# Layer-norm of the node features and its transposes spread over the weight-product schedule, with four feature tiles held in the late part of the count buffer

A Trainium2 kernel in raw Bass, reviewed for correctness before it was run.

## The reference

~~~python
import numpy as np
import jax
import jax.numpy as jnp
def _softmax(x, axis=-1):
    return jax.nn.softmax(x, axis=axis)
def _gelu(x):
    return jax.nn.gelu(x, approximate=True)
def _silu(x):
    return jax.nn.silu(x)
def _sigmoid(x):
    return jax.nn.sigmoid(x)
def _layernorm(x, axis=-1, eps=1e-05):
    m = jnp.mean(x, axis=axis, keepdims=True)
    v = jnp.var(x, axis=axis, keepdims=True)
    return (x - m) / jnp.sqrt(v + eps)
def _scatter_add(tgt, idx, src, axis=0):
    return tgt.at[idx].add(src)
def _segment_sum(src, seg, n):
    return jax.ops.segment_sum(src, seg, n)
kernel_name = 'mk_gnn_ffn_d1_gnn_r8_6b59af'
def setup_inputs(seed: int=0):
    np.random.seed(seed)
    _w = jnp.asarray
    def _rec_inputs():
        import jax
        import jax.numpy as jnp
        _gk = jax.random.key(seed)
        x = -0.0002928 + 1 * jax.random.normal(jax.random.fold_in(_gk, 1), (1250, 512), jnp.float32)
        src = jax.random.randint(jax.random.fold_in(_gk, 2), (20000,), 0, 1250, jnp.int32)
        dst = jax.random.randint(jax.random.fold_in(_gk, 3), (20000,), 0, 1250, jnp.int32)
        _o = jnp.argsort(dst, stable=True)
        src = src[_o]
        dst = dst[_o]
        return (x, src, dst)
    x, src, dst = _rec_inputs()
    def _L0_gnn_setup():
        import jax, jax.numpy as jnp
        import numpy as np
        N, IN_DIM, OUT_DIM, H = (1024, 512, 512, 4)
        E = 16384
        HC = H * OUT_DIM
        key = jax.random.key(seed)
        ks = jax.random.split(key, 12)
        s = 1.0 / np.sqrt(IN_DIM)
        return {'x': jax.random.normal(ks[0], (N, IN_DIM), dtype=jnp.float32), 'edge_index': jax.random.randint(ks[1], (2, E), 0, N, dtype=jnp.int64), 'Wq': jax.random.normal(ks[2], (IN_DIM, HC), dtype=jnp.float32) * s, 'bq': jnp.zeros((HC,), dtype=jnp.float32), 'Wk': jax.random.normal(ks[3], (IN_DIM, HC), dtype=jnp.float32) * s, 'bk': jnp.zeros((HC,), dtype=jnp.float32), 'Wv': jax.random.normal(ks[4], (IN_DIM, HC), dtype=jnp.float32) * s, 'bv': jnp.zeros((HC,), dtype=jnp.float32), 'Wskip': jax.random.normal(ks[5], (IN_DIM, HC), dtype=jnp.float32) * s, 'bskip': jnp.zeros((HC,), dtype=jnp.float32), 'Wlin': jax.random.normal(ks[6], (HC, OUT_DIM), dtype=jnp.float32) / np.sqrt(HC), 'blin': jnp.zeros((OUT_DIM,), dtype=jnp.float32), 'gamma': jnp.ones((OUT_DIM,), dtype=jnp.float32), 'beta': jnp.zeros((OUT_DIM,), dtype=jnp.float32)}
    _L0_gnn_all = _L0_gnn_setup()
    _L0_gnn_in = {k: v for k, v in _L0_gnn_all.items() if k in ('Wq', 'bq', 'Wk', 'bk', 'Wv', 'bv', 'Wskip', 'bskip', 'Wlin', 'blin', 'gamma', 'beta')}
    del _L0_gnn_all
    def _L0_ffn_setup():
        import jax, jax.numpy as jnp
        import numpy as np
        MARK_AX = 0
        OP_AND = 1
        OP_OR = 2
        OP_XOR = 3
        ALU_LO = 16
        ALU_HI = 32
        AX_CARRY_LO = 48
        AX_CARRY_HI = 64
        OUTPUT_LO = 80
        OUTPUT_HI = 96
        NIB_A = 0
        NIB_B = 1
        OP_START = 16
        RESULT = 64
        GE_DIM = 160
        N_ROWS = 8
        B, S, D = (8, 512, 512)
        def _decode_nibble(x_bd, start):
            bits = x_bd[..., start:start + 16] > 0.5
            return jnp.argmax(bits, axis=-1).astype(x_bd.dtype)
        def _mlp2(x, w1, b1, w2, b2):
            h = jax.nn.relu(jnp.einsum('bsrd,de->bsre', x, w1) + b1)
            return jnp.einsum('bsrd,de->bsre', h, w2) + b2
        def _forward(x_bd, and_w1, and_b1, and_w2, and_b2, or_w1, or_b1, or_w2, or_b2, xor_w1, xor_b1, xor_w2, xor_b2):
            a_lo = _decode_nibble(x_bd, ALU_LO)
            a_hi = _decode_nibble(x_bd, ALU_HI)
            b_lo = _decode_nibble(x_bd, AX_CARRY_LO)
            b_hi = _decode_nibble(x_bd, AX_CARRY_HI)
            Bsz, Ssz, _ = x_bd.shape
            x_ge = jnp.zeros((Bsz, Ssz, N_ROWS, GE_DIM), x_bd.dtype)
            x_ge = x_ge.at[..., 0, NIB_A].set(a_lo).at[..., 1, NIB_A].set(a_hi)
            x_ge = x_ge.at[..., 0, NIB_B].set(b_lo).at[..., 1, NIB_B].set(b_hi)
            x_ge = x_ge.at[..., :, OP_START + 28].set(x_bd[..., OP_OR, None])
            x_ge = x_ge.at[..., :, OP_START + 29].set(x_bd[..., OP_XOR, None])
            x_ge = x_ge.at[..., :, OP_START + 30].set(x_bd[..., OP_AND, None])
            y_and = _mlp2(x_ge, and_w1, and_b1, and_w2, and_b2)
            y_or = _mlp2(x_ge, or_w1, or_b1, or_w2, or_b2)
            y_xor = _mlp2(x_ge, xor_w1, xor_b1, xor_w2, xor_b2)
            is_and = x_bd[..., OP_AND] > 0.5
            is_or = x_bd[..., OP_OR] > 0.5
            is_xor = x_bd[..., OP_XOR] > 0.5
            sel = jnp.where(is_and[..., None, None], y_and, jnp.where(is_or[..., None, None], y_or, y_xor))
            active = (x_bd[..., MARK_AX] >= 0.5) & (is_and | is_or | is_xor)
            res_lo = jnp.clip(jnp.round(sel[..., 0, RESULT]), 0, 15).astype(jnp.int32)
            res_hi = jnp.clip(jnp.round(sel[..., 1, RESULT]), 0, 15).astype(jnp.int32)
            amask = active.astype(x_bd.dtype)[..., None]
            add_lo = 2.0 * jax.nn.one_hot(res_lo, 16, dtype=x_bd.dtype) * amask
            add_hi = 2.0 * jax.nn.one_hot(res_hi, 16, dtype=x_bd.dtype) * amask
            out = x_bd.at[..., OUTPUT_LO:OUTPUT_LO + 16].add(add_lo)
            out = out.at[..., OUTPUT_HI:OUTPUT_HI + 16].add(add_hi)
            return out
        key = jax.random.key(seed)
        ks = jax.random.split(key, 7)
        inp = {'x_bd': jax.random.uniform(ks[0], (B, S, D), dtype=jnp.float32)}
        for i, op in enumerate(['and', 'or', 'xor']):
            inp[op + '_w1'] = jax.random.normal(ks[1 + 2 * i], (GE_DIM, GE_DIM), jnp.float32) * 0.08
            inp[op + '_b1'] = jnp.zeros((GE_DIM,), jnp.float32)
            inp[op + '_w2'] = jax.random.normal(ks[2 + 2 * i], (GE_DIM, GE_DIM), jnp.float32) * 0.08
            inp[op + '_b2'] = jnp.zeros((GE_DIM,), jnp.float32)
        return inp
    _L0_ffn_all = _L0_ffn_setup()
    _L0_ffn_in = {k: v for k, v in _L0_ffn_all.items() if k in ('and_w1', 'and_b1', 'and_w2', 'and_b2', 'or_w1', 'or_b1', 'or_w2', 'or_b2', 'xor_w1', 'xor_b1', 'xor_w2', 'xor_b2')}
    del _L0_ffn_all
    return {'x': x, 'src': src, 'dst': dst, 'L0_gnn_Wq': _L0_gnn_in['Wq'], 'L0_gnn_bq': _L0_gnn_in['bq'], 'L0_gnn_Wk': _L0_gnn_in['Wk'], 'L0_gnn_bk': _L0_gnn_in['bk'], 'L0_gnn_Wv': _L0_gnn_in['Wv'], 'L0_gnn_bv': _L0_gnn_in['bv'], 'L0_gnn_Wskip': _L0_gnn_in['Wskip'], 'L0_gnn_bskip': _L0_gnn_in['bskip'], 'L0_gnn_Wlin': _L0_gnn_in['Wlin'], 'L0_gnn_blin': _L0_gnn_in['blin'], 'L0_gnn_gamma': _L0_gnn_in['gamma'], 'L0_gnn_beta': _L0_gnn_in['beta'], 'L0_ffn_and_w1': _L0_ffn_in['and_w1'], 'L0_ffn_and_b1': _L0_ffn_in['and_b1'], 'L0_ffn_and_w2': _L0_ffn_in['and_w2'], 'L0_ffn_and_b2': _L0_ffn_in['and_b2'], 'L0_ffn_or_w1': _L0_ffn_in['or_w1'], 'L0_ffn_or_b1': _L0_ffn_in['or_b1'], 'L0_ffn_or_w2': _L0_ffn_in['or_w2'], 'L0_ffn_or_b2': _L0_ffn_in['or_b2'], 'L0_ffn_xor_w1': _L0_ffn_in['xor_w1'], 'L0_ffn_xor_b1': _L0_ffn_in['xor_b1'], 'L0_ffn_xor_w2': _L0_ffn_in['xor_w2'], 'L0_ffn_xor_b2': _L0_ffn_in['xor_b2']}
def reference(x, src, dst, L0_gnn_Wq, L0_gnn_bq, L0_gnn_Wk, L0_gnn_bk, L0_gnn_Wv, L0_gnn_bv, L0_gnn_Wskip, L0_gnn_bskip, L0_gnn_Wlin, L0_gnn_blin, L0_gnn_gamma, L0_gnn_beta, L0_ffn_and_w1, L0_ffn_and_b1, L0_ffn_and_w2, L0_ffn_and_b2, L0_ffn_or_w1, L0_ffn_or_b1, L0_ffn_or_w2, L0_ffn_or_b2, L0_ffn_xor_w1, L0_ffn_xor_b1, L0_ffn_xor_w2, L0_ffn_xor_b2):
    import jax
    import jax.numpy as jnp
    def _L0_gnn_ref(x, edge_index, Wq, bq, Wk, bk, Wv, bv, Wskip, bskip, Wlin, blin, gamma, beta):
        import jax, jax.numpy as jnp
        import numpy as np
        N, IN_DIM, OUT_DIM, H = (1024, 512, 512, 4)
        E = 16384
        HC = H * OUT_DIM
        n = x.shape[0]
        src, dst = (edge_index[0], edge_index[1])
        q = (x @ Wq + bq).reshape(n, H, OUT_DIM)
        k = (x @ Wk + bk).reshape(n, H, OUT_DIM)
        v = (x @ Wv + bv).reshape(n, H, OUT_DIM)
        alpha = jnp.einsum('ehc,ehc->eh', q[dst], k[src]) / np.sqrt(OUT_DIM)
        amax = jax.ops.segment_max(alpha, dst, num_segments=n)
        ex = jnp.exp(alpha - amax[dst])
        denom = jax.ops.segment_sum(ex, dst, num_segments=n)
        attn = ex / denom[dst]
        msg = attn[:, :, None] * v[src]
        agg = jax.ops.segment_sum(msg, dst, num_segments=n).reshape(n, HC)
        x_attn = agg + x @ Wskip + bskip
        x_lin = x_attn @ Wlin + blin
        h = x_lin + x_attn[:, :OUT_DIM]
        mu = jnp.mean(h, axis=-1, keepdims=True)
        var = jnp.mean((h - mu) ** 2, axis=-1, keepdims=True)
        return gamma * (h - mu) / jnp.sqrt(var + 1e-05) + beta
    def _L0_ffn_ref(x_bd, and_w1, and_b1, and_w2, and_b2, or_w1, or_b1, or_w2, or_b2, xor_w1, xor_b1, xor_w2, xor_b2):
        import jax, jax.numpy as jnp
        import numpy as np
        MARK_AX = 0
        OP_AND = 1
        OP_OR = 2
        OP_XOR = 3
        ALU_LO = 16
        ALU_HI = 32
        AX_CARRY_LO = 48
        AX_CARRY_HI = 64
        OUTPUT_LO = 80
        OUTPUT_HI = 96
        NIB_A = 0
        NIB_B = 1
        OP_START = 16
        RESULT = 64
        GE_DIM = 160
        N_ROWS = 8
        B, S, D = (8, 512, 512)
        def _decode_nibble(x_bd, start):
            bits = x_bd[..., start:start + 16] > 0.5
            return jnp.argmax(bits, axis=-1).astype(x_bd.dtype)
        def _mlp2(x, w1, b1, w2, b2):
            h = jax.nn.relu(jnp.einsum('bsrd,de->bsre', x, w1) + b1)
            return jnp.einsum('bsrd,de->bsre', h, w2) + b2
        def _forward(x_bd, and_w1, and_b1, and_w2, and_b2, or_w1, or_b1, or_w2, or_b2, xor_w1, xor_b1, xor_w2, xor_b2):
            a_lo = _decode_nibble(x_bd, ALU_LO)
            a_hi = _decode_nibble(x_bd, ALU_HI)
            b_lo = _decode_nibble(x_bd, AX_CARRY_LO)
            b_hi = _decode_nibble(x_bd, AX_CARRY_HI)
            Bsz, Ssz, _ = x_bd.shape
            x_ge = jnp.zeros((Bsz, Ssz, N_ROWS, GE_DIM), x_bd.dtype)
            x_ge = x_ge.at[..., 0, NIB_A].set(a_lo).at[..., 1, NIB_A].set(a_hi)
            x_ge = x_ge.at[..., 0, NIB_B].set(b_lo).at[..., 1, NIB_B].set(b_hi)
            x_ge = x_ge.at[..., :, OP_START + 28].set(x_bd[..., OP_OR, None])
            x_ge = x_ge.at[..., :, OP_START + 29].set(x_bd[..., OP_XOR, None])
            x_ge = x_ge.at[..., :, OP_START + 30].set(x_bd[..., OP_AND, None])
            y_and = _mlp2(x_ge, and_w1, and_b1, and_w2, and_b2)
            y_or = _mlp2(x_ge, or_w1, or_b1, or_w2, or_b2)
            y_xor = _mlp2(x_ge, xor_w1, xor_b1, xor_w2, xor_b2)
            is_and = x_bd[..., OP_AND] > 0.5
            is_or = x_bd[..., OP_OR] > 0.5
            is_xor = x_bd[..., OP_XOR] > 0.5
            sel = jnp.where(is_and[..., None, None], y_and, jnp.where(is_or[..., None, None], y_or, y_xor))
            active = (x_bd[..., MARK_AX] >= 0.5) & (is_and | is_or | is_xor)
            res_lo = jnp.clip(jnp.round(sel[..., 0, RESULT]), 0, 15).astype(jnp.int32)
            res_hi = jnp.clip(jnp.round(sel[..., 1, RESULT]), 0, 15).astype(jnp.int32)
            amask = active.astype(x_bd.dtype)[..., None]
            add_lo = 2.0 * jax.nn.one_hot(res_lo, 16, dtype=x_bd.dtype) * amask
            add_hi = 2.0 * jax.nn.one_hot(res_hi, 16, dtype=x_bd.dtype) * amask
            out = x_bd.at[..., OUTPUT_LO:OUTPUT_LO + 16].add(add_lo)
            out = out.at[..., OUTPUT_HI:OUTPUT_HI + 16].add(add_hi)
            return out
        return _forward(x_bd, and_w1, and_b1, and_w2, and_b2, or_w1, or_b1, or_w2, or_b2, xor_w1, xor_b1, xor_w2, xor_b2)
    edge_index = jnp.stack([src, dst])
    x = x + _L0_gnn_ref(_layernorm(x, axis=-1), edge_index, L0_gnn_Wq, L0_gnn_bq, L0_gnn_Wk, L0_gnn_bk, L0_gnn_Wv, L0_gnn_bv, L0_gnn_Wskip, L0_gnn_bskip, L0_gnn_Wlin, L0_gnn_blin, L0_gnn_gamma, L0_gnn_beta)
    x = x + _L0_ffn_ref(_layernorm(x, axis=-1)[None], L0_ffn_and_w1, L0_ffn_and_b1, L0_ffn_and_w2, L0_ffn_and_b2, L0_ffn_or_w1, L0_ffn_or_b1, L0_ffn_or_w2, L0_ffn_or_b2, L0_ffn_xor_w1, L0_ffn_xor_b1, L0_ffn_xor_w2, L0_ffn_xor_b2)[0]
    return x
_drawn_inputs = setup_inputs
def setup_inputs(seed=0):
    import zlib
    import numpy as np
    out = dict(_drawn_inputs(seed))
    spreads = {'L0_gnn_bq': (0.0, 0.378),
     'L0_gnn_bk': (0.0, 2.0),
     'L0_gnn_bv': (0.0, 0.1),
     'L0_gnn_bskip': (0.0, 0.1),
     'L0_gnn_blin': (0.0, 0.1),
     'L0_gnn_gamma': (1.0, 0.2),
     'L0_gnn_beta': (0.0, 0.1),
     'L0_ffn_and_b1': (0.0, 2.0),
     'L0_ffn_and_b2': (0.0, 2.0),
     'L0_ffn_or_b1': (0.0, 2.0),
     'L0_ffn_or_b2': (0.0, 2.0),
     'L0_ffn_xor_b1': (0.0, 2.0),
     'L0_ffn_xor_b2': (0.0, 0.1)}
    factors = {'L0_ffn_and_w1': 98.409,
     'L0_ffn_and_w2': 97.303,
     'L0_ffn_or_w1': 145.137,
     'L0_ffn_or_w2': 200.0,
     'L0_ffn_xor_w2': 200.0,
     'L0_ffn_xor_w1': 58.284}
    for name, (base, spread) in spreads.items():
        noise = np.random.default_rng([zlib.crc32(name.encode()), seed]).standard_normal(out[name].shape)
        drawn = base * np.exp(spread * noise) if base else spread * noise
        out[name] = jnp.asarray(drawn.astype(out[name].dtype))
    for name, factor in factors.items():
        out[name] = (out[name] * factor).astype(out[name].dtype)
    return out
~~~

## The kernel before

This version passed the check below.

Parts that the change does not touch are left out, as marked.

~~~python
from contextlib import ExitStack
import numpy as np
import concourse.bass as bass
from concourse import mybir
F32 = mybir.dt.float32
F32R = mybir.dt.float32r
BF16 = mybir.dt.bfloat16
F16 = mybir.dt.float16
I32 = mybir.dt.int32
U16 = mybir.dt.uint16
U8 = mybir.dt.uint8
ALU = mybir.AluOpType
ACT = mybir.ActivationFunctionType
AX_X = mybir.AxisListType.X
N = 1250
E = 20000
D = 512
H = 4
P = 128
R = 128
NT = -(-N // R)
ER = 125
ET = E // ER
KC = D // P
T_GROUPS = [(0, 4), (4, 4), (8, 2)]
T_SLOT = [2, 3, 4, 5, 0, 1, 2, 3, 4, 5]
T_SLOTS = 6
T_COLS = [(0, 512), (512, 512), (1024, N - 1024)]
NS = -(-N // P)
XW = NS * P
LAST_ROWS = N - (NS - 1) * P
SPARE = 2 * ER
RESULTS = 3
RING = 13
MARGIN = 2
SCALE = 1.0 / float(np.sqrt(D))
MASKED = 1.0e30
EPS = 1e-5
BANK = 512
HID = 160
FEAT = 6
ROUND = 12582912.0
LO_HI_OUT = 80
G_PROD, M_PROD, K_PROD = range(3)
LAST_G = 3 * (H - 1)
COLS = [(0, 512), (512, 512), (1024, N - 1024)]
PLANES = 6
NP = -(-N // PLANES)
SUMS = 3
NIBBLES = 0x0F0F0F0F
EDGE_ROWS = [(0, 112), (112, ER - 112)]
ONE_BITS = 127 * 2.0 ** 23
PT_GROUPS = [(0, 4), (4, 4), (8, 2)]
TURNED = [(0, (2, 0)), (1, (2, 0)), (2, (2, 0)), (3, (2, 1)), (4, (3, 0)), (5, (3, 1)), (6, (3, 2)), (7, (3, 3)),
          (8, (4, 0)), (9, (4, 1))]
X_FIRST = 4
def window(d):
    share = E * R // N
    return range(max(0, (share * d - SPARE) // ER), min(ET, -(-(share * (d + 1) + SPARE) // ER)))
def quarter(some, i):
    return some[len(some) * i // KC:len(some) * (i + 1) // KC]
def tiles_begun(d):
    return [t for t in window(d) if d == 0 or t not in window(d - 1)]
def windows_of(t):
    return [d for d in range(NT) if t in window(d)]
def uses_before(d, t):
    return sum(len(window(e)) for e in range(d)) + len([u for u in window(d) if u < t])
def product_jobs():
    jobs = []
    for p in range(3 * H):
        for i in range(KC):
            for t, before in TURNED:
                if before == (p, i):
                    jobs.append(("T", t))
            jobs.append(("P", p, i))
    return jobs
JOBS = product_jobs()
def bank_of(*job):
    return JOBS.index(job) % KC
def operands(p):
    h, kind = divmod(p, 3)
    return [5 * h + 2 * kind + i for i in range(2 if kind < K_PROD else 1)]
def graph_layer(nc, x, src, dst, weights, bias_cols, blin, gamma, beta, mlp_w1, mlp_w2, mlp_b2, out):
    mats = nc.dram_tensor("products", [2 * H, P, 2, KC, D], F32).ap()
    with ExitStack() as ctx:
        at = [(nc.sbuf_base + 511) // 512 * 512]
        sizes = {F32: 4, F32R: 4, I32: 4, BF16: 2, F16: 2, U16: 2}
        def put(name, shape, dt):
            t = nc.alloc_sbuf_tensor_at(name, shape, dt, offset=at[0])
            at[0] += (int(np.prod(shape[1:])) * sizes[dt] + 31) // 32 * 32
            return t
        def sem(name):
            return ctx.enter_context(nc.semaphore(name))
        xT_at = at[0]
        xT = [put(f"xT_{s}", [P, KC, XW], F32R) for s in ("hi", "lo")]
        first_at = at[0]
        count = put("count", [P, NT, PLANES * NP], U16)
        acc = put("acc", [P, NT, D], F32)
        ident = put("ident", [P, P], F32)
        g0 = put("g0", [P, H, KC], F32)
        cd = put("cd", [P, NT, H], F32)
        cconst = put("cconst", [P, H], F32)
        rowsum = put("rowsum", [P, NT], F32)
        has = put("has", [P, NT], F32)
        total = put("total", [1, 1], F32)
        total_i = put("total_i", [1, 1], I32)
        bytesum = put("bytesum", [1, SUMS], F32)
        ones = put("ones", [P, P], F32)
        top = put("top", [P, NT], F32)
        shift = put("shift", [P, NT], F32)
# ... lines 111 to 116 left out
        eps_pow = put("eps_pow", [P, NT], F32)
        stats = put("stats", [P, NT, 6], F32)
        mv = put("mv", [P, NT, 2], F32)
        veps = put("veps", [P, NT], F32)
        rstd = put("rstd", [P, NT], F32)
        nmr = put("nmr", [P, NT], F32)
        big = put("big", [P, 1], F32)
        row_mask = put("row_mask", [3 * FEAT, 2], F32)
# ... lines 125 to 140 left out
        packed = put("packed", [P, NP], I32)
        nibble = [put(f"nibble{i}", [P, NP], I32) for i in range(2)]
        bcol = put("bcol", [P, 4, H * KC], F32)
        bpart = put("bpart", [P, H * KC, 4], F32R)
# ... lines 145 to 152 left out
        at_plane = edge_i[:, 0, :].bitcast(F32)
        spill = edge_i[:, 1, :].bitcast(BF16)[:, 0:NP]
        again_src = stage[1][:].rearrange("p k n -> p (k n)").bitcast(BF16)[:, 0:N]
        uv_rows = stage[0][0:2 * H, 0:2, :]
        rows = stage[0][0:4, 2, :]
        cd_rows = stage[1][0:2 * H].rearrange("p k n -> p (k n)")[:, 0:XW]
        assert at[0] <= nc.sbuf_usable_end, at[0] - nc.sbuf_usable_end
        at[0] = ring_at
        srow_bc = put("srow_bc", [P, D], F32)
        assert at[0] <= ring_at + 2 * RING * NP, at[0] - ring_at
        at[0] = edge_p_at
        vrow_bc = put("vrow_bc", [P, D], F32)
        assert at[0] <= edge_p_at + 2 * 4 * ET + 4 * NP, at[0] - edge_p_at
        at[0] = xT_at
        early = [put(f"early{i}", [P, KC, D], F32) for i in range(2)]
        assert at[0] <= first_at, at[0] - first_at
        at[0] = first_at
        feat3 = put("feat3", [P, 2, 3 * FEAT], F32R)
        featT = put("featT", [3 * FEAT, 2, R], F32R)
        assert at[0] <= first_at + 2 * N, at[0] - first_at
        at[0] = arena
        tail_at = at[0]
        mbuf = put("mbuf", [P, 2, KC, D], F32R)
        gbuf = put("gbuf", [P, 2, KC, D], F32R)
        tT = put("tT", [P, 2, KC, T_SLOTS, P], F32R)
        pT = put("pT", [P, 2, NS, P], F32R)
        y = put("y", [P, 2, NS, D], F32R)
        maskb = put("maskb", [P, N], BF16)
        prob = [put(f"prob{i}", [P, N], F32) for i in range(2)]
        assert at[0] <= nc.sbuf_usable_end, at[0] - nc.sbuf_usable_end
        at[0] = arena
        gamma_bc = put("gamma_bc", [P, D], F32)
        beta_bc = put("beta_bc", [P, D], F32)
# ... lines 186 to 190 left out
        w1_raw = xz[2][0:3 * FEAT, 0:3 * HID]
        assert at[0] <= arena + 2 * KC * D * 4, at[0] - arena
        ps_s = ctx.enter_context(nc.psum_tensor("ps_s", [P, 3 * BANK], F32))
        ps_t = ctx.enter_context(nc.psum_tensor("ps_t", [P, 2, BANK], F32))
        ps_o = ctx.enter_context(nc.psum_tensor("ps_o", [P, BANK], F32))
        ps_r = ctx.enter_context(nc.psum_tensor("ps_r", [P, 2, BANK], F32))
# ... lines 197 to 226 left out
        again_ready, again_used, again_saved = sem("again_ready"), sem("again_used"), sem("again_saved")
        ln_var, ln_rstd, xn_ready = sem("ln_var"), sem("ln_rstd"), sem("xn_ready")
        xt_done, xt_hi, xt_free = sem("xt_done"), sem("xt_hi"), sem("xt_free")
        bias_parts, uv_done, uv_saved, uvT_done = (sem("bias_parts"), sem("uv_done"), sem("uv_saved"),
# ... lines 231 to 237 left out
        skip_done, skip_free = sem("skip_done"), sem("skip_free")
        rot_done, rot_hi, rot_free = sem("rot_done"), sem("rot_hi"), sem("rot_free")
        scores_done, mask_ready, top_ready = sem("scores_done"), sem("mask_ready"), sem("top_ready")
        shift_ready, nbias_ready, exp_done = sem("shift_ready"), sem("nbias_ready"), sem("exp_done")
        prob_ready, zcl_ready, zinv_ready = sem("prob_ready"), sem("zcl_ready"), sem("zinv_ready")
        pt_done, pt_hi, pt_free = sem("pt_done"), sem("pt_hi"), sem("pt_free")
        out_ps, acc_ready = sem("out_ps"), sem("acc_ready")
        h_var, h_rstd, h_norm, h_res = sem("h_var"), sem("h_rstd"), sem("h_norm"), sem("h_res")
        z_var, z_rstd, z_norm = sem("z_var"), sem("z_rstd"), sem("z_norm")
        rows_marked, w1_ready, gate_ready = sem("rows_marked"), sem("w1_ready"), sem("gate_ready")
        feat_ready, z_final, o_ready = sem("feat_ready"), sem("z_final"), sem("o_ready")
        block = ctx.enter_context(nc.Block())
        def raw(n):
            return early[n - 2] if n in (2, 3) else stage[n % 2]
        def last_use(n):
            h, m = divmod(n, 5)
            return 3 * h + (0, 0, 1, 2, 2)[m]
        t_jobs = {1: [(1, 0), (1, 1)], 3: [(1, 2), (1, 3)], 5: [(2, 0)], 7: [(2, 1)]}
        next_jobs = {NT: [(0, 0), (0, 1)], NT + 1: [(0, 2), (0, 3)]}
        fill = {}
        highs = {}
        for last in (False, True):
            for t in range(NT - 2):
                fill[last, "y", t] = t
            c = NT - 2
            saved = NT - 2
            for k in range(NT + 6):
                if last and 0 <= k - 5 < NT:
                    fill[last, "hid", k - 5] = c
                    c += 2
                for job in t_jobs.get(k, []) + ([] if last else next_jobs.get(k, [])):
                    fill[last, "t", job] = c
                    highs[last, c] = saved
# ... lines 271 to 280 left out
        LAST_Y = fill[False, "y", NT - 1]
        LAST_T = fill[False, "t", t_jobs[7][-1]]
# ... lines 283 to 285 left out
        def t_part(g, part):
            a, w = T_GROUPS[g]
            return ([part], w) if w == 4 else ([2 * part, 2 * part + 1], w)
        def t_slice(s, c, g):
            a, w = T_GROUPS[g]
            return tT[:, s, c, T_SLOT[a]:T_SLOT[a] + w, :].rearrange("p t r -> p (t r)")[:, 0:T_COLS[g][1]]
        def t_bank(local, g, j):
            return ps_r[:, local % 2, T_GROUPS[g][1] * P * j:T_GROUPS[g][1] * P * j + T_COLS[g][1]]
        def g0_row(h):
            return g0[:, bass.ds(h, 1), :].rearrange("p h k -> p (h k)")
        def g0_col(h, c):
            return g0[:, bass.ds(h, 1), c]
        def cd_col(h, d):
            return cd[0:R, d, bass.ds(h, 1)]
        def rot(h, local):
            return 4 + 20 * h + local
        @block.sync
        def _(sp):
            for k in range(KC):
                for n in range(2):
                    sp.dma_start(stage[n][:, k, :], weights[n][0][:, k, :]).then_inc(first_in[n][k], 16)
            sp.dma_start(bcol[:], bias_cols).then_inc(bias_in, 16)
            for n in (3, 2):
                sp.dma_start(early[n - 2][:], weights[n][0]).then_inc(early_in[n - 2], 16)
            for i, ends in enumerate((src, dst)):
                for a, w in EDGE_ROWS:
                    sp.dma_start(edge_i[a:a + w, i, :], ends[a:a + w, :]).then_inc(edges_in, 16)
            full = R * (NT - 1)
            sp.dma_start(acc[:, 0:NT - 1, :], x[0:full, :].rearrange("(t p) n -> p t n", p=R)).then_inc(x_in, 16)
            sp.wait_ge(pads_ready, 1)
            sp.dma_start(acc[0:LAST_ROWS, NT - 1, :], x[full:N, :]).then_inc(x_in, 16)
            for n in range(4, 5 * H):
                if n < 6:
                    sp.wait_ge(first_lo, 2 * KC)
                else:
                    sp.wait_ge(split_ready[n % 2], n // 2 - 1)
                sp.dma_start(stage[n % 2][:], weights[n % 5][n // 5]).then_inc(stage_in[n % 2], 16)
            sp.wait_ge(onehot_used, uses_before(NT, 0))
            sp.dma_start(srow_bc[0:R, :], blin.partition_broadcast(R)).then_inc(blin_in, 16)
            sp.wait_ge(prod_done, 12 * H)
            for i in range(KC):
# ... lines 327 to 341 left out
            for t in range(NT + 4):
# ... lines 343 to 347 left out
                if t >= 4:
                    done = t - 4
                    sp.wait_ge(o_ready, done + 1)
                    rows = min(R, N - R * done)
                    sp.dma_start(out[R * done:R * done + rows, :], acc[0:rows, done, :]).then_inc(out_done, 16)
            sp.wait_ge(out_done, 16 * NT)
        @block.gpsimd
        def _(pool):
            nc.gpsimd.iota(node_id[0:ER, :], [[1, XW]], base=0, channel_multiplier=0,
                           allow_small_or_imprecise_dtypes=True).then_inc(ids_ready, 1)
            nc.gpsimd.memset(ones[:], 1.0).then_inc(pool_step, 1)
            nc.gpsimd.memset(ident[:], 0.0).then_inc(pool_step, 1)
            nc.gpsimd.memset(sel[:], 0.0).then_inc(pool_step, 1)
            nc.gpsimd.memset(eps_pow[:], -0.5).then_inc(pool_step, 1)
            nc.gpsimd.memset(big[:], MASKED).then_inc(pool_step, 1)
            nc.gpsimd.memset(bpad[:].bitcast(F32), 0.0).then_inc(pool_step, 1)
            pool.wait_ge(pool_step, 6)
            nc.gpsimd.affine_select(out=ident[:], in_=ident[:], compare_op=ALU.not_equal, fill=1.0, base=0,
                                    pattern=[[-1, P]], channel_multiplier=1).then_inc(consts_ready, 1)
# ... lines 367 to 374 left out
            def store_product(p, i):
                pool.wait_ge(prod_free, 4 * p + i + 1)
                pool.dma_start(mats[2 * (p // 3) + p % 3, :, :, i],
                               prod_parts[:, :, i, :].bitcast(F32)).then_inc(prod_out[i], 16)
            steps = [6]
            def link(ins):
                steps[0] += 1
                ins.then_inc(pool_step, 1)
                pool.wait_ge(pool_step, steps[0])
            def factors(t, ready):
                link(nc.gpsimd.tensor_scalar(veps[0:R, t], mv[0:R, t, 1], EPS, None, ALU.add))
                link(nc.gpsimd.tensor_tensor(rstd[0:R, t], veps[0:R, t], eps_pow[0:R, t], ALU.pow))
                link(nc.gpsimd.tensor_tensor(nmr[0:R, t], mv[0:R, t, 0], rstd[0:R, t], ALU.mult))
                nc.gpsimd.tensor_scalar(nmr[0:R, t], nmr[0:R, t], -1.0, None, ALU.mult).then_inc(ready, 1)
            for p in range(3 * H):
                for i in range(KC):
                    if p % 3 != K_PROD:
                        store_product(p, i)
                if p == 1:
                    pool.wait_ge(ln_var, 1)
                    factors(slice(0, X_FIRST), ln_rstd)
                if p == 2:
                    pool.wait_ge(ln_var, 2)
                    factors(slice(X_FIRST, NT), ln_rstd)
            pool.wait_ge(tail_in, 7 * 16)
            link(nc.gpsimd.memset(row_mask[:, 0:1], 1.0))
            for base, way in ((-FEAT, 1), (2 * FEAT - 1, -1)):
                link(nc.gpsimd.affine_select(out=row_mask[:, 0:1], in_=row_mask[:, 0:1], compare_op=ALU.is_ge,
                                             fill=0.0, base=base, pattern=[[0, 1]], channel_multiplier=way))
            nc.gpsimd.tensor_scalar(row_mask[:, 1:2], row_mask[:, 0:1], -1.0, 1.0, ALU.mult,
                                    ALU.add).then_inc(rows_marked, 1)
            def choice(t):
                z, w, gate = xz[t % RESULTS], s_w[t % 2], s_gate[t % 2]
                pool.wait_ge(z_norm, t + 1)
                if t >= 2:
                    pool.wait_ge(z_final, t - 1)
                link(nc.gpsimd.tensor_scalar(s_flag, z[0:R, 1:4], 0.5, None, ALU.is_gt))
                nc.gpsimd.tensor_scalar(gate, z[0:R, 0:1], 0.5, 2.0, ALU.is_ge, ALU.mult)
# ... lines 413 to 420 left out
            for k in range(2, NT + 5):
                if 0 <= k - 4 < NT:
                    choice(k - 4)
                if 0 <= k - 5 < NT:
                    t = k - 5
                    pool.wait_ge(z_final, t + 1)
                    nc.gpsimd.tensor_tensor(acc[0:R, t, :], xz[t % RESULTS][0:R, :], acc[0:R, t, :],
                                            ALU.add).then_inc(o_ready, 1)
                if k - 2 < NT:
                    pool.wait_ge(xres_in, 16 * (k - 1))
                    link(nc.gpsimd.tensor_tensor(xres[0:R, :], xres[0:R, :], beta_bc[0:R, :], ALU.add))
                    pool.wait_ge(h_var, k - 1)
                    factors(slice(k - 2, k - 1), h_rstd)
                if 0 <= k - 3 < NT:
                    pool.wait_ge(z_var, k - 2)
                    factors(slice(k - 3, k - 2), z_rstd)
                if k - 2 < NT:
                    a = acc[0:R, k - 2, :]
                    pool.wait_ge(h_norm, k - 1)
                    link(nc.gpsimd.tensor_tensor(a, a, gamma_bc[0:R, :], ALU.mult))
                    nc.gpsimd.tensor_tensor(a, a, xres[0:R, :], ALU.add).then_inc(h_res, 1)
        @block.scalar
        def _(act):
            def split_hi(p, odd):
                for n in operands(p):
                    if n % 2 == odd:
                        if n == 3:
                            act.wait_ge(diag_ready, 1)
                        elif n == 2:
                            act.wait_ge(early_in[odd], 16)
                        else:
                            act.wait_ge(stage_in[odd], 16 * (n // 2 - 1))
                        if n >= 4:
                            act.wait_ge(prod_done, 4 * last_use(n - 4) + 4)
                        nc.scalar.activation(opnd[n % 4][0][:], raw(n)[:], ACT.Copy).then_inc(hi_ready[odd], 1)
            def pack_counts(d):
                act.wait_ge(onehot_used, sum(len(window(t)) for t in range(d + 1)))
                if d:
                    act.wait_ge(nibbles_ready, d)
                    act.wait_ge(count_saved, SUMS * d)
                nc.scalar.activation(packed[0:R, :], ps_s[0:R, 0:NP], ACT.Copy).then_inc(packed_ready, 1)
            def save_counts(d):
                act.wait_ge(nibbles_ready, d + 1)
                planes = count[0:R, d, :].rearrange("p (b two n) -> p two b n", two=2, n=NP)
                for half in range(2):
                    digits = nibble[half][0:R, :].bitcast(U8).rearrange("p (n b) -> p b n", b=4)
                    nc.scalar.activation(planes[:, half], digits[:, 0:PLANES // 2, :], ACT.Copy,
                                         accum_out=planesum[0:R, d, half:half + 1]).then_inc(count_saved, 1)
                top_byte = packed[0:R, :].bitcast(U8).rearrange("p (n b) -> p b n", b=4)[:, 3, :]
                nc.scalar.activation(spill[0:R, :], top_byte, ACT.Copy,
                                     accum_out=planesum[0:R, d, 2:3]).then_inc(count_saved, 1)
            def save_product_hi(p, i):
                h, kind = divmod(p, 3)
                if kind == K_PROD:
                    if h == 0:
                        act.wait_ge(prod_done, 4 * p + i + 1)
                        nc.scalar.activation(acc[:, i, :], wbank[bank_of("P", p, i)], ACT.Copy).then_inc(prod_free, 1)
                    if h == H - 1:
                        act.wait_ge(prod_free, 4 * p + i + 1)
                        act.wait_ge(prod_out[i], 32 * H)
                        nc.scalar.activation(prod[0][:, i, :], acc[:, i, :], ACT.Copy).then_inc(prod_hi, 1)
                    return
                act.wait_ge(prod_done, 4 * p + i + 1)
                if p:
                    act.wait_ge(prod_out[i], 16 * (2 * h + kind))
                nc.scalar.activation(prod[0][:, i, :], wbank[bank_of("P", p, i)],
                                     ACT.Copy).then_inc(prod_hi, 1)
            def turned_hi(t):
                act.wait_ge(xt_done, t + 1)
                nc.scalar.activation(xT[0][:, :, R * t:R * t + R],
                                     wbank[bank_of("T", t)].rearrange("p (k r) -> p k r", k=KC),
                                     ACT.Copy).then_inc(xt_hi, 1)
            def norm_x(tiles):
                for t in tiles:
                    nc.scalar.activation(acc[0:R, t, :], acc[0:R, t, :], ACT.Identity, scale=rstd[0:R, t:t + 1],
                                         bias=nmr[0:R, t:t + 1]).then_inc(xn_ready, 1)
            for k in range(KC):
                for n in range(2):
                    act.wait_ge(first_in[n][k], 16)
                    nc.scalar.activation(opnd[n][0][:, k, :], stage[n][:, k, :], ACT.Copy).then_inc(first_hi, 1)
            split_hi(1, 1)
            split_hi(1, 0)
            for job in JOBS:
                if job[0] == "T":
                    turned_hi(job[1])
                    continue
                _, p, i = job
                if i == 0 and 0 < p < 3 * H - 1:
                    split_hi(p + 1, 1)
                save_product_hi(p, i)
                if i == 0 and 0 < p < 3 * H - 1:
                    split_hi(p + 1, 0)
                if i == 1 and 1 < p <= NT + 1:
                    save_counts(p - 2)
                if i == KC - 1 and 0 < p <= NT:
                    pack_counts(p - 1)
                if p == 1 and i == KC - 1:
                    act.wait_ge(ln_rstd, 1)
                    norm_x(range(0, X_FIRST))
                if p == 2 and i in (1, 2):
                    act.wait_ge(ln_rstd, 2)
                    norm_x(range(X_FIRST, X_FIRST + 3) if i == 1 else range(X_FIRST + 3, NT))
            def mask(d):
                nc.scalar.activation(maskb[0:R, :], count[0:R, d, 0:N], ACT.Relu, scale=-MASKED,
                                     bias=big[0:R, 0:1]).then_inc(mask_ready, 1)
            def rotating_hi(h, local, kind, a):
                r = rot(h, local)
                act.wait_ge(rot_done, r + 1)
                if kind == "y":
                    nc.scalar.activation(y[:, 0, a, :], ps_r[:, local % 2, :], ACT.Copy).then_inc(rot_hi, 1)
                    return
                parts, w = t_part(*a)
                for j, c in enumerate(parts):
                    ins = nc.scalar.activation(t_slice(0, c, a[0]), t_bank(local, a[0], j), ACT.Identity,
                                               bias=g0_now[:, c:c + 1])
                ins.then_inc(rot_hi, 1)
            def pt_high(h, d, groups):
                for j in groups:
                    a, w = PT_GROUPS[j]
                    m = 3 * (NT * h + d) + j
                    act.wait_ge(pt_done, m + 1)
                    nc.scalar.activation(pT[:, 0, a:a + w, 0:R],
                                         ps_t[:, (3 * d + j) % 2, 0:w * R].rearrange("p (k r) -> p k r", k=w),
                                         ACT.Copy).then_inc(pt_hi, 1)
            def tail(k):
                if 0 <= k - 2 < NT:
                    t = k - 2
                    act.wait_ge(h_rstd, t + 1)
                    normed(acc[0:R, t, :], t, h_norm)
            def tail_result(k):
                if 0 <= k - 4 < NT:
                    t = k - 4
                    act.wait_ge(z_rstd, t + 1)
                    if t >= RESULTS:
                        act.wait_ge(o_ready, t - RESULTS + 1)
                    normed(xz[t % RESULTS][0:R, :], t, z_norm)
            def normed(dst, t, ready):
                nc.scalar.activation(dst, acc[0:R, t, :], ACT.Identity, scale=rstd[0:R, t:t + 1],
                                     bias=nmr[0:R, t:t + 1]).then_inc(ready, 1)
            def take_g0(h):
                nc.scalar.activation(g0_now[:], g0_row(h), ACT.Copy).then_inc(g0_taken, 1)
                act.wait_ge(g0_taken, h + 1)
            act.wait_ge(g0_ready, 1)
            take_g0(0)
            for c in range(KC):
                rotating_hi(0, c - KC, "t", (0, c))
            act.wait_ge(count_final, 1)
            mask(0)
            def head(h, last):
                for t in range(NT - 2):
                    rotating_hi(h, t, "y", t)
                for d in range(NT + 4 if last else NT + 2):
# ... lines 573 to 577 left out
                    if d < NT:
                        act.wait_ge(nbias_ready, n + 1)
                        nc.scalar.activation(prob[d % 2][0:R, :], prob[d % 2][0:R, :], ACT.Exp, scale=SCALE,
                                             bias=nbias[0:R, d:d + 1]).then_inc(exp_done, 1)
                        if not (last and d == NT - 1):
                            act.wait_ge(top_ready, n + 2)
                            mask((d + 1) % NT)
                    if not last and d == NT:
# ... lines 586 to 598 left out
        def _(dve):
            steps = [0]
            def link(ins):
                steps[0] += 1
                ins.then_inc(dve_step, 1)
                dve.wait_ge(dve_step, steps[0])
            def split_lo(p, odd):
                for n in operands(p):
# ... lines 607 to 630 left out
            def skip_lo(i):
                dve.wait_ge(prod_hi, 8 * H + i + 1)
                nc.vector.tensor_tensor(prod[1][:, i, :], acc[:, i, :], prod[0][:, i, :].bitcast(F32),
                                        ALU.subtract).then_inc(ksplit_ready, 1)
            def save_product(p, some):
                h, kind = divmod(p, 3)
                for i in some:
# ... lines 638 to 640 left out
                    if kind == K_PROD:
                        a = acc[:, i, :]
                        nc.vector.tensor_tensor(a, wbank[bank_of("P", p, i)], a, ALU.add).then_inc(prod_free, 1)
                        continue
# ... lines 645 to 647 left out
                    ins.then_inc(prod_free, 1)
            def edge_places():
                dve.wait_ge(edges_in, 32 * len(EDGE_ROWS))
                dve.wait_ge(ids_ready, 1)
                link(nc.vector.tensor_copy(edge_f[0:ER], edge_i[0:ER]))
                source, place = edge_f[0:ER, 0, :], at_plane[0:ER, :]
                link(nc.vector.tensor_scalar(place, source, -float(NP // 2), 1.0 / NP, ALU.add, ALU.mult))
                link(nc.vector.tensor_scalar(place, place, ROUND, None, ALU.add))
                link(nc.vector.tensor_scalar(place, place, ROUND, None, ALU.subtract))
                nc.vector.scalar_tensor_tensor(out=edge_p[0:ER, 0, :], in0=place, scalar=-float(NP), in1=source,
                                               op0=ALU.mult, op1=ALU.add)
                link(nc.vector.tensor_scalar(weight_i[0:ER, :], place, 4 * 2.0 ** 23, ONE_BITS, ALU.mult, ALU.add))
            def x_moments(tiles):
                dve.wait_ge(x_in, 32)
                for t in tiles:
                    nc.vector.bn_stats(stats[0:R, t, :], acc[0:R, t, :]).then_inc(dve_step, 1)
                    steps[0] += 1
            def x_variances(tiles):
                dve.wait_ge(dve_step, steps[0])
                for t in tiles:
                    ins = nc.vector.bn_aggr(mv[0:R, t, :], stats[0:R, t, :])
                ins.then_inc(ln_var, 1)
            def turned_lo(t):
                dve.wait_ge(xt_hi, t + 1)
                nc.vector.tensor_tensor(xT[1][:, :, R * t:R * t + R],
                                        wbank[bank_of("T", t)].rearrange("p (k r) -> p k r", k=KC),
                                        xT[0][:, :, R * t:R * t + R].bitcast(F32),
                                        ALU.subtract).then_inc(xt_free, 1)
            def next_onehots(p, i):
                p, i = (p, i + 1) if i < KC - 1 else (p + 1, 0)
                if 0 < p <= NT:
                    onehots(quarter(tiles_begun(p - 1), i))
            nc.vector.memset(acc[LAST_ROWS // 32 * 32:P, NT - 1, :], 0.0).then_inc(pads_ready, 1)
            for k in range(KC):
                for n in range(2):
# ... lines 683 to 687 left out
            for k in range(KC):
                diagonal = early[1][:, k, P * k:P * k + P]
                ins = nc.vector.tensor_tensor(diagonal, diagonal, ident[:], ALU.add)
            ins.then_inc(diag_ready, 1)
            dve.wait_ge(bias_in, 16)
# ... lines 693 to 707 left out
            for job in JOBS:
# ... lines 709 to 724 left out
                                            ALU.subtract).then_inc(g0_ready, 1)
                next_onehots(p, i)
                if i == 1 and 1 < p <= NT + 1:
                    digits(p - 2)
                save_product(p, [i])
                if p == 0:
                    if i == 0:
                        split_lo(1, 0)
                    if i == 2:
                        edge_places()
                elif i < 2 and p + 1 < 3 * H:
                    split_lo(p + 1, 1 - i)
                if p == 1 and i in (1, 2):
                    x_moments(range(2 * i - 2, 2 * i))
                    if i == 2:
                        x_variances(range(0, X_FIRST))
                if p == 2 and i < 3:
                    x_moments(range(X_FIRST + 2 * i, X_FIRST + 2 * i + 2))
                    if i == 2:
                        x_variances(range(X_FIRST, NT))
                if p == 3 * H - 1:
                    if i == 1:
                        dve.wait_ge(brow_done, 1)
                        nc.vector.tensor_copy(rows, ps_brow).then_inc(brow_saved, 1)
                    if i == 2:
                        dve.wait_ge(cd_rows_done, 1)
                        dve.wait_ge(split_ready[1], 5 * H // 2 - 1)
                        nc.vector.tensor_copy(cd_rows, ps_s[0:2 * H, 0:XW]).then_inc(cd_rows_saved, 1)
                    if i:
                        skip_lo(i - 1)
                    if i == KC - 1:
                        skip_lo(i)
# ... lines 757 to 829 left out
            def add_out(h, d):
# ... lines 831 to 833 left out
                nc.vector.scalar_tensor_tensor(out=acc[0:R, d, :], in0=ps_o[0:R, :], scalar=zinv[0:R, d:d + 1],
                                               in1=acc[0:R, d, :], op0=ALU.mult, op1=ALU.add).then_inc(acc_ready, 1)
            tails = [0]
            def chain(ins):
# ... lines 838 to 840 left out
            def moments(t, src, ready):
                chain(nc.vector.bn_stats(stats[0:R, t, :], src))
                nc.vector.bn_aggr(mv[0:R, t, :], stats[0:R, t, :]).then_inc(ready, 1)
            s_bits = small[0:R, 0:64]
            s_nib = small[0:R, 0:4]
# ... lines 846 to 975 left out
        def _(pe):
# ... lines 977 to 986 left out
            def block(p, i):
# ... lines 988 to 993 left out
                bank_free("P", p, i)
                cols = slice(P * i, P * i + P)
                for k in range(KC):
                    ins = mm3(wbank[bank_of("P", p, i)], [left[s][:, k, cols] for s in range(2)],
# ... lines 998 to 1009 left out
                    pe.wait_ge(first_lo, 2 * k + 2)
                    for i in range(KC):
                        ins = mm3(wbank[i], [opnd[0][s][:, k, P * i:P * i + P] for s in range(2)],
                                  [opnd[1][s][:, k, :] for s in range(2)], k == 0, k == KC - 1)
                        if k == KC - 1:
                            ins.then_inc(prod_done, 1)
                uv_parts(0, opnd[0], opnd[1])
            def turn_x(t):
                bank_free("T", t)
                pe.wait_ge(xn_ready, t + 1)
                for k in range(KC):
                    ins = nc.tensor.transpose(wbank[bank_of("T", t)][:, R * k:R * k + R],
                                              acc[0:R, t, P * k:P * k + P], ident[0:R, 0:R])
                ins.then_inc(xt_done, 1)
            def uv_parts(h, wq, wk):
                if h == 0:
                    pe.wait_ge(bias_parts, 1)
                for a, (w, b) in enumerate(((wq, 1), (wk, 0))):
                    for k in range(KC):
                        at = 2 * H * (KC * h + k)
                        for s in range(2):
                            ins = nc.tensor.matmul(ps_uv[:, a, :], bpad[:, b, at:at + 2 * H], w[s][:, k, :],
                                                   start=(h == 0 and k == 0 and s == 0),
                                                   stop=(h == H - 1 and k == KC - 1 and s == 1))
                if h == H - 1:
# ... lines 1035 to 1153 left out
            def transposes(h, d, groups):
                n = NT * h + d
                pe.wait_ge(prob_ready, n + 1)
                for j in groups:
                    a, w = PT_GROUPS[j]
                    pe.wait_ge(pt_free, 3 * n + (2 if j == 2 else 1))
                    for k in range(w):
                        rows = P if a + k < NS - 1 else LAST_ROWS
# ... lines 1162 to 1232 left out
_INS = ["x", "src", "dst", "Wq", "Wk", "Wv", "Wlin", "Wskip", "biases", "blin", "gamma", "beta", "mlp_w1",
        "mlp_w2", "mlp_b2"]
def kernel(**inputs):
# ... lines 1236 to 1264 left out
    ap = {n: nc.dram_tensor(f"in_{n}", a.shape, mybir.dt.from_np(a.dtype), kind="ExternalInput").ap()
          for n, a in arrays.items()}
    out = nc.dram_tensor("out_0", (N, D), F32, kind="ExternalOutput").ap()
# ... lines 1268 to 1272 left out
~~~

## The change

The first four tiles of `x` are loaded into `x_aside`, which borrows the part of `count` that is filled last, so they no longer share `acc[:, 0:4]` with the skip-product sums. That frees the moments, normalisation and transposes from having to finish before product 2. They are spread over later jobs through `MEASURED`, `NORMED` and a new `TURNED`, with the transposes placed in the lighter skip-product phases. One pass of `factors` now serves all ten tiles.

~~~diff
--- before.py
+++ after.py
@@ -50,11 +50,12 @@
 NIBBLES = 0x0F0F0F0F
 EDGE_ROWS = [(0, 112), (112, ER - 112)]
 ONE_BITS = 127 * 2.0 ** 23
 PT_GROUPS = [(0, 4), (4, 4), (8, 2)]
-TURNED = [(0, (2, 0)), (1, (2, 0)), (2, (2, 0)), (3, (2, 1)), (4, (3, 0)), (5, (3, 1)), (6, (3, 2)), (7, (3, 3)),
-          (8, (4, 0)), (9, (4, 1))]
-X_FIRST = 4
+X_ASIDE = 4
+TURNED = [(t, (5, t)) for t in range(4)] + [(t, (8, t - 4)) for t in range(4, 8)] + [(8, (11, 0)), (9, (11, 1))]
+MEASURED = [(t, (1, 2 + t)) for t in range(2)] + [(t, (2 + (t - 2) // 4, (t - 2) % 4)) for t in range(2, NT)]
+NORMED = [(t, (4, t)) for t in range(4)] + [(t, (7, t - 4)) for t in range(4, 8)] + [(8, (10, 1)), (9, (10, 2))]
 def window(d):
     share = E * R // N
     return range(max(0, (share * d - SPARE) // ER), min(ET, -(-(share * (d + 1) + SPARE) // ER)))
 def quarter(some, i):
@@ -94,8 +95,10 @@
         xT_at = at[0]
         xT = [put(f"xT_{s}", [P, KC, XW], F32R) for s in ("hi", "lo")]
         first_at = at[0]
         count = put("count", [P, NT, PLANES * NP], U16)
+        aside_at = first_at + (NT - X_ASIDE) * PLANES * NP * 2
+        acc_at = at[0]
         acc = put("acc", [P, NT, D], F32)
         ident = put("ident", [P, P], F32)
         g0 = put("g0", [P, H, KC], F32)
         cd = put("cd", [P, NT, H], F32)
@@ -165,8 +168,11 @@
         assert at[0] <= edge_p_at + 2 * 4 * ET + 4 * NP, at[0] - edge_p_at
         at[0] = xT_at
         early = [put(f"early{i}", [P, KC, D], F32) for i in range(2)]
         assert at[0] <= first_at, at[0] - first_at
+        at[0] = (aside_at + 31) // 32 * 32
+        x_aside = put("x_aside", [P, X_ASIDE, D], F32)
+        assert at[0] <= acc_at, at[0] - acc_at
         at[0] = first_at
         feat3 = put("feat3", [P, 2, 3 * FEAT], F32R)
         featT = put("featT", [3 * FEAT, 2, R], F32R)
         assert at[0] <= first_at + 2 * N, at[0] - first_at
@@ -246,8 +252,10 @@
         z_var, z_rstd, z_norm = sem("z_var"), sem("z_rstd"), sem("z_norm")
         rows_marked, w1_ready, gate_ready = sem("rows_marked"), sem("w1_ready"), sem("gate_ready")
         feat_ready, z_final, o_ready = sem("feat_ready"), sem("z_final"), sem("o_ready")
         block = ctx.enter_context(nc.Block())
+        def x_tile(t):
+            return x_aside[0:R, t, :] if t < X_ASIDE else acc[0:R, t, :]
         def raw(n):
             return early[n - 2] if n in (2, 3) else stage[n % 2]
         def last_use(n):
             h, m = divmod(n, 5)
@@ -310,9 +318,11 @@
             for i, ends in enumerate((src, dst)):
                 for a, w in EDGE_ROWS:
                     sp.dma_start(edge_i[a:a + w, i, :], ends[a:a + w, :]).then_inc(edges_in, 16)
             full = R * (NT - 1)
-            sp.dma_start(acc[:, 0:NT - 1, :], x[0:full, :].rearrange("(t p) n -> p t n", p=R)).then_inc(x_in, 16)
+            x_tiles = x[0:full, :].rearrange("(t p) n -> p t n", p=R)
+            sp.dma_start(x_aside[:], x_tiles[:, 0:X_ASIDE, :]).then_inc(x_in, 16)
+            sp.dma_start(acc[:, X_ASIDE:NT - 1, :], x_tiles[:, X_ASIDE:NT - 1, :]).then_inc(x_in, 16)
             sp.wait_ge(pads_ready, 1)
             sp.dma_start(acc[0:LAST_ROWS, NT - 1, :], x[full:N, :]).then_inc(x_in, 16)
             for n in range(4, 5 * H):
                 if n < 6:
@@ -389,14 +399,11 @@
             for p in range(3 * H):
                 for i in range(KC):
                     if p % 3 != K_PROD:
                         store_product(p, i)
-                if p == 1:
+                if p == MEASURED[-1][1][0]:
                     pool.wait_ge(ln_var, 1)
-                    factors(slice(0, X_FIRST), ln_rstd)
-                if p == 2:
-                    pool.wait_ge(ln_var, 2)
-                    factors(slice(X_FIRST, NT), ln_rstd)
+                    factors(slice(0, NT), ln_rstd)
             pool.wait_ge(tail_in, 7 * 16)
             link(nc.gpsimd.memset(row_mask[:, 0:1], 1.0))
             for base, way in ((-FEAT, 1), (2 * FEAT - 1, -1)):
                 link(nc.gpsimd.affine_select(out=row_mask[:, 0:1], in_=row_mask[:, 0:1], compare_op=ALU.is_ge,
@@ -489,12 +496,13 @@
                 act.wait_ge(xt_done, t + 1)
                 nc.scalar.activation(xT[0][:, :, R * t:R * t + R],
                                      wbank[bank_of("T", t)].rearrange("p (k r) -> p k r", k=KC),
                                      ACT.Copy).then_inc(xt_hi, 1)
-            def norm_x(tiles):
-                for t in tiles:
-                    nc.scalar.activation(acc[0:R, t, :], acc[0:R, t, :], ACT.Identity, scale=rstd[0:R, t:t + 1],
-                                         bias=nmr[0:R, t:t + 1]).then_inc(xn_ready, 1)
+            def norm_x(t):
+                if t == 0:
+                    act.wait_ge(ln_rstd, 1)
+                nc.scalar.activation(x_tile(t), x_tile(t), ACT.Identity, scale=rstd[0:R, t:t + 1],
+                                     bias=nmr[0:R, t:t + 1]).then_inc(xn_ready, 1)
             for k in range(KC):
                 for n in range(2):
                     act.wait_ge(first_in[n][k], 16)
                     nc.scalar.activation(opnd[n][0][:, k, :], stage[n][:, k, :], ACT.Copy).then_inc(first_hi, 1)
@@ -513,14 +521,11 @@
                 if i == 1 and 1 < p <= NT + 1:
                     save_counts(p - 2)
                 if i == KC - 1 and 0 < p <= NT:
                     pack_counts(p - 1)
-                if p == 1 and i == KC - 1:
-                    act.wait_ge(ln_rstd, 1)
-                    norm_x(range(0, X_FIRST))
-                if p == 2 and i in (1, 2):
-                    act.wait_ge(ln_rstd, 2)
-                    norm_x(range(X_FIRST, X_FIRST + 3) if i == 1 else range(X_FIRST + 3, NT))
+                for t, slot in NORMED:
+                    if slot == (p, i):
+                        norm_x(t)
             def mask(d):
                 nc.scalar.activation(maskb[0:R, :], count[0:R, d, 0:N], ACT.Relu, scale=-MASKED,
                                      bias=big[0:R, 0:1]).then_inc(mask_ready, 1)
             def rotating_hi(h, local, kind, a):
@@ -656,16 +661,16 @@
                 link(nc.vector.tensor_scalar(place, place, ROUND, None, ALU.subtract))
                 nc.vector.scalar_tensor_tensor(out=edge_p[0:ER, 0, :], in0=place, scalar=-float(NP), in1=source,
                                                op0=ALU.mult, op1=ALU.add)
                 link(nc.vector.tensor_scalar(weight_i[0:ER, :], place, 4 * 2.0 ** 23, ONE_BITS, ALU.mult, ALU.add))
-            def x_moments(tiles):
-                dve.wait_ge(x_in, 32)
-                for t in tiles:
-                    nc.vector.bn_stats(stats[0:R, t, :], acc[0:R, t, :]).then_inc(dve_step, 1)
-                    steps[0] += 1
-            def x_variances(tiles):
+            def x_moments(t):
+                if t == 0:
+                    dve.wait_ge(x_in, 48)
+                nc.vector.bn_stats(stats[0:R, t, :], x_tile(t)).then_inc(dve_step, 1)
+                steps[0] += 1
+            def x_variances():
                 dve.wait_ge(dve_step, steps[0])
-                for t in tiles:
+                for t in range(NT):
                     ins = nc.vector.bn_aggr(mv[0:R, t, :], stats[0:R, t, :])
                 ins.then_inc(ln_var, 1)
             def turned_lo(t):
                 dve.wait_ge(xt_hi, t + 1)
@@ -733,16 +738,13 @@
                     if i == 2:
                         edge_places()
                 elif i < 2 and p + 1 < 3 * H:
                     split_lo(p + 1, 1 - i)
-                if p == 1 and i in (1, 2):
-                    x_moments(range(2 * i - 2, 2 * i))
-                    if i == 2:
-                        x_variances(range(0, X_FIRST))
-                if p == 2 and i < 3:
-                    x_moments(range(X_FIRST + 2 * i, X_FIRST + 2 * i + 2))
-                    if i == 2:
-                        x_variances(range(X_FIRST, NT))
+                for t, slot in MEASURED:
+                    if slot == (p, i):
+                        x_moments(t)
+                        if t == NT - 1:
+                            x_variances()
                 if p == 3 * H - 1:
                     if i == 1:
                         dve.wait_ge(brow_done, 1)
                         nc.vector.tensor_copy(rows, ps_brow).then_inc(brow_saved, 1)
@@ -1018,9 +1020,9 @@
                 bank_free("T", t)
                 pe.wait_ge(xn_ready, t + 1)
                 for k in range(KC):
                     ins = nc.tensor.transpose(wbank[bank_of("T", t)][:, R * k:R * k + R],
-                                              acc[0:R, t, P * k:P * k + P], ident[0:R, 0:R])
+                                              x_tile(t)[:, P * k:P * k + P], ident[0:R, 0:R])
                 ins.then_inc(xt_done, 1)
             def uv_parts(h, wq, wk):
                 if h == 0:
                     pe.wait_ge(bias_parts, 1)
~~~

## The check

The check is the build for the chip, then a run in the instruction-level simulator with its race detector on. The run must end, and the outputs must be finite and agree with the reference within bounds. The ways it can end:

A. it passes
B. a data race: two accesses to the same memory (SBUF, PSUM or DRAM) that nothing orders, a PSUM bank conflict among them
C. a semaphore race: a wait that different increments can meet, or an increment or clear that is not ordered with a wait and can change what the wait sees
D. deadlock or hang: instructions wait on each other for ever, whether the build finds the cycle, the simulator stops, or the run times out
E. NaN or inf turns up in an output or on the way
F. wrong values: finite, but they differ from the reference by more than the check allows
G. a read of memory that was never written or still holds another tile's data, or an access out of bounds
H. the build refuses the kernel: no space, an operand or instruction that the hardware rules do not allow, or a check of the builder such as low-precision accumulation
I. the chip stops the program with an error

## The review, before the run

**Placement of `x_aside`.** `PLANES * NP * 2` is 2508 bytes, so `aside_at` is 15048 past `first_at`, rounded to 15072. The tile takes 8192 bytes and ends at 23264, inside the 25088 of `count`. It overlaps `count` slices 6 to 9 only.
- Slice 5 ends at 15048, so `save_counts(5)` at (7,1) is safe.
- `save_counts(6)` runs on ACT at (8,1). By then ACT has passed `act.wait_ge(xt_done, t + 1)` for tile 3, so the last transpose from `x_aside` is over. Safe.

**Load and moments.** Three DMAs add 48 to `x_in`, and `dve.wait_ge(x_in, 48)` asks for all of them. The pad memset still precedes the last load through `pads_ready`. Safe.

**Factors and normalisation.** `ln_var` is raised once, at (3,3). Pool consumes it after the p = 3 stores, and ACT waits for `ln_rstd` at (4,0). The in-place normalise therefore follows every `bn_stats`. `xn_ready` counts tiles in order. No cycle found.

**`acc`.** Columns 0 to 3 now hold only skip products. Once loaded, columns 4 to 9 keep `x` until they are turned, and no visible code but the in-place normalise writes them earlier.

**Late transposes.** Tile 9 is turned just before P(11,1), and DVE takes `cd_rows` at (11,2). The PE code that reads `xT` for that is not shown. It needs an explicit wait on `xt_free`, because T9 is job 54 and no job 58 reuses its bank. This is a secondary doubt.

**`prod_free`: the least trusted place.** One counter is raised by two engines. DVE raises it for products 0 and 1, and ACT raises it for product 2 (`K_PROD`, `h == 0`). Readers treat the value as a position: `pool.wait_ge(prod_free, 4 * p + i + 1)`, and presumably PE's `bank_free` in the same way. That holds only if ACT's increment for (2,0) comes after DVE's for (1,3).

Before the change, T0, T1 and T2 sat ahead of P(2,0). P(2,0) was job 11 and shared a bank with job 7, P(1,3). PE had to wait for `prod_free >= 8` before P(2,0), so ACT's ninth increment could not come early.

After the change no T job precedes (5,0). P(2,0) is job 8, and its bank predecessor is job 4, P(1,0), so `prod_free >= 5` suffices. Other paths that might restore the order:
- The split of operand 4 is done by DVE at (1,1), after `save_product(1, [1])`. That gives only 6.
- `pack_counts(0)` on ACT waits for 19 uses of one-hots. DVE makes the last of these in `next_onehots(1, 2)`, ahead of `save_product` for (1,2) and (1,3).
- `split_hi(3, 1)` waits for a stage load and `prod_done >= 4`.
- `save_product_hi(2, 0)` waits only for `prod_done >= 9`.

Nothing visible holds ACT's (2,0) increment behind DVE's (1,2) or (1,3). DVE meanwhile has two saves, `x_moments(0)` and four new one-hot tiles to get through, so it can well be behind.

Seven DVE increments plus ACT's one make 8. Pool's wait for (1,3) then passes before DVE has written that low part, and the DMA stores stale data. Two unordered increments can meet the same wait. That is a semaphore race, with data races behind it.

The transition from 2 to 3 is sound. DVE's (3,0) save needs ACT's `prod_hi` for that block, which follows ACT's (2,3) in program order.

**Numerics and build.** The arithmetic is unchanged, the asserts hold, and dtypes match the old calls.

Chances: A 14%, B 13%, C 60%, D 5%, E 1%, F 3%, G 2%, H 1%, I 1%.

Forecast: C

## The result

The version failed with a semaphore race.

~~~text
SemaphoreRace: Activation (I-889) increments semaphore 139:prod_free from 8 to 9 and is not ordered after Pool (I-333)'s wait for it >= 7, which can be met by DVE (I-1757) (incremented it to 7) and also by this update: on hardware the wait may pass after either.
~~~

## The repair

A later version passed the same check. Against the failing version:

~~~diff
--- before.py
+++ after.py
@@ -475,18 +475,19 @@
                                          accum_out=planesum[0:R, d, half:half + 1]).then_inc(count_saved, 1)
                 top_byte = packed[0:R, :].bitcast(U8).rearrange("p (n b) -> p b n", b=4)[:, 3, :]
                 nc.scalar.activation(spill[0:R, :], top_byte, ACT.Copy,
                                      accum_out=planesum[0:R, d, 2:3]).then_inc(count_saved, 1)
             def save_product_hi(p, i):
                 h, kind = divmod(p, 3)
                 if kind == K_PROD:
                     if h == 0:
                         act.wait_ge(prod_done, 4 * p + i + 1)
+                        act.wait_ge(prod_free, 4 * p + i)
                         nc.scalar.activation(acc[:, i, :], wbank[bank_of("P", p, i)], ACT.Copy).then_inc(prod_free, 1)
                     if h == H - 1:
                         act.wait_ge(prod_free, 4 * p + i + 1)
                         act.wait_ge(prod_out[i], 32 * H)
                         nc.scalar.activation(prod[0][:, i, :], acc[:, i, :], ACT.Copy).then_inc(prod_hi, 1)
                     return
                 act.wait_ge(prod_done, 4 * p + i + 1)
                 if p:
                     act.wait_ge(prod_out[i], 16 * (2 * h + kind))
~~~

## Why

`prod_free` is one counter raised by two engines, and its readers use its value as a position. For product 0 and product 1, DVE raises it in `save_product`, giving increments 1 to 8. For product 2, `K_PROD` with `h == 0`, ACT raises it in `save_product_hi`, giving increments 9 to 12. Pool reads it with `pool.wait_ge(prod_free, 4 * p + i + 1)`. The wait named in the message, `>= 7`, is the one for product (1, 2).

That wait means "block (1, 2) is saved" only if ACT's increment for (2, 0) cannot arrive while DVE is still at six. In the failing version, `act.wait_ge(prod_done, 4 * p + i + 1)` asks only that PE has computed (2, 0).

The other waits leave a gap:
- `pack_counts(0)` on ACT, at (1, 3), needs all 19 tiles of `window(0)` used.
- DVE makes the last of them in `next_onehots(1, 2)`, ahead of `save_product(1, [2])`. This path therefore guarantees six increments and no more.

Six from DVE and one from ACT make 7. Pool's wait can then pass before DVE has saved (1, 2). In the simulated run the order was harmless, since ACT's update went from 8 to 9. The detector objected because nothing enforced that order.

The passing version had an order that the change removed:
- Pool, at `p == 1`, first ran `store_product` for (1, 0) to (1, 3), waiting for 5 to 8.
- It then ran `factors(slice(0, X_FIRST), ln_rstd)`.
- ACT at (1, 3) waited with `act.wait_ge(ln_rstd, 1)`, ahead of its work for (2, 0).

So the ninth increment, ACT's first, followed all four of these Pool waits. The change moves `factors` to the end of p = 3 and ACT's wait to tile 0 at (4, 0), after all of product 2.

A second order went as well. T0, T1 and T2 used to stand ahead of P(2, 0), making it job 11, in the same bank as job 7, P(1, 3). Now it is job 8, behind job 4, P(1, 0). How strictly `bank_free` waits is in lines left out, so this path is likely but not shown.

The repair adds one line, `act.wait_ge(prod_free, 4 * p + i)`, before ACT's copy and increment. For (2, 0) it waits for 8, and the only increments that can make 8 by then are DVE's. Once it passes, every wait up to 8 is already satisfied by DVE, so ACT's update cannot be the one that meets it. For i = 1 to 3 it waits for 9 to 11, which ACT's own earlier increments reach. This is a cure: it restores the order that the position reading needs. The diff has no other changed line.

The check shows one report, so whether Pool's wait for 8 or PE's bank waits would have been reported too is not settled. By the same count Pool's wait for 8 was exposed. What bytes a premature store would send is inferred, since the body of `save_product` is partly left out.

## On a chip

Yes, potentially: Pool could pass its wait early and store a block of `prod_parts` whose part from DVE is not yet written, giving wrong products with no error. This rests on the tool's own words, "on hardware the wait may pass after either", and on the Trainium skill's architecture overview, which says engines run in parallel and synchronise only through semaphores. How often the timing would go wrong is not shown.

## The review in hindsight

The forecast was right, for the reason the tool gave. The deciding step was to treat `prod_free` as a counter with two writers and ask what holds ACT's (2, 0) increment behind DVE's (1, 2) and (1, 3). The bound of six from the `pack_counts(0)` wait matches the reported wait for 7.

Two flaws are real but small. The review explained the old order only by the bank rotation, which leans on `bank_free`, whose body is left out. It missed the fully printed chain from Pool's `store_product` waits through `ln_rstd` to `act.wait_ge(ln_rstd, 1)` at (1, 3). It recorded ACT's wait for `ln_rstd` at (4, 0) and found the normalisation in order, without asking what else the old wait had ordered.

It also paired the count 7 only with PE starting P(2, 2), and Pool with 8. The wait that tripped was Pool's for 7, the store of (1, 2).

## What to carry to other kernels

When two engines increment one semaphore and readers treat its value as a position, every hand-over between the two writers must be ordered by some wait, and that wait should be named for each one. An order that comes from an unrelated wait can disappear when that work is rescheduled.

Before moving a wait to a later slot, list every increment that used to follow it and find what orders each one now. A run that happens to increment in the right order proves nothing about the order being enforced.
